# A change to a kernel

A Trainium2 kernel in raw Bass. Each change is traced through the code before it is run; then its result is given, and at the end why.

## The inputs

From the reference program:

~~~python
kernel_name = 'mk_adaln_attn_ffn_d2_seqx_r4_ca2e54'
~~~

The reference program's inputs, by name, type and shape:

~~~text
x: float32 [16, 256, 256]
fside_BxSxS_0: float32 [16, 256, 256]
itok_B_0_5: int32 [16]
itok_B_0_63: int32 [16]
condB_zX: float32 [16]
condB_zY: float32 [16]
condB_zR: float32 [16]
itok_B_0_15: int32 [16]
L0_cond_braak_embed: float32 [6, 256]
L0_attn_w_qkv: float32 [768, 256]
L0_attn_b_qkv: float32 [768]
L0_attn_w_out: float32 [256, 256]
L0_attn_b_out: float32 [256]
L0_cond2_W: float32 [64, 256, 256]
L0_cond2_b: float32 [64, 256]
L0_ffn_w_gate: float32 [704, 256]
L0_ffn_w_up: float32 [704, 256]
L0_ffn_w_down: float32 [256, 704]
L1_attn_g_norm: float32 [256]
L1_attn_W_qkv: float32 [256, 3072]
L1_attn_W_out: float32 [1024, 256]
L1_attn_pm: float32 [2, 16, 16, 64]
L1_cond2_fc1_w: float32 [1024, 256]
L1_cond2_fc1_b: float32 [1024]
L1_cond2_fc2_w: float32 [192, 1024]
L1_cond2_fc2_b: float32 [192]
L1_cond2_experts_w: float32 [16, 64, 1024]
L1_cond2_experts_b: float32 [16, 64]
L1_ffn_w_router: float32 [8, 256]
L1_ffn_W1: float32 [8, 1024, 256]
L1_ffn_b1: float32 [8, 1024]
L1_ffn_W2: float32 [8, 256, 1024]
L1_ffn_b2: float32 [8, 256]
L1_ffn_Ws1: float32 [1024, 256]
L1_ffn_bs1: float32 [1024]
L1_ffn_Ws2: float32 [256, 1024]
L1_ffn_bs2: float32 [256]
~~~

## The kernel

This version passes the check below. Parts that the changes do not touch are left out, as marked.

~~~python
from contextlib import ExitStack
import numpy as np
import concourse.bass as bass
from concourse import mybir
F32 = mybir.dt.float32
BF16 = mybir.dt.bfloat16
F32R = mybir.dt.float32r
U32 = mybir.dt.uint32
I32 = mybir.dt.int32
ALU = mybir.AluOpType
ACT = mybir.ActivationFunctionType
AX = mybir.AxisListType
B = 16
TOK = 4096
FFN = 704
T = 256
NT = (2 * TOK + 8 * (T - 1)) // T
NS = NT * T
SCALE = 1.0 / float(np.sqrt(1 + 2 / 8))
MAGIC = 1.5 * 2.0 ** 22
WORDS = 53200
KEEP = 9280
def flat_tokens(tokens):
    for t in tokens:
        if isinstance(t, list):
            yield from flat_tokens(t)
        else:
            yield t
class Engine:
    def __init__(self, sem):
        self.sem, self.n, self.queue, self.seen = sem, 0, [], {}
    def wait(self, *tokens):
        need = {}
        for sem, v in flat_tokens(tokens):
            need[sem] = max(need.get(sem, 0), v)
        for sem, v in need.items():
            if self.seen.get(sem, 0) < v:
                self.seen[sem] = v
                self.queue.append(lambda e, sem=sem, v=v: e.wait_ge(sem, v))
    def __call__(self, f, *tokens):
        self.wait(*tokens)
        self.n += 1
        self.queue.append(lambda e: f(e).then_inc(self.sem, 1))
        return (self.sem, self.n)
    def quiet(self, f, *tokens):
        self.wait(*tokens)
        self.queue.append(lambda e: f(e))
    @property
    def last(self):
        return (self.sem, self.n)
    def emit(self, e):
        for f in self.queue:
            f(e)
class Landing:
    def __init__(self, sem):
        self.sem, self.n = sem, 0
    def __call__(self, eng, f, *tokens):
        eng.wait(*tokens)
        self.n += 16
        eng.queue.append(lambda e: f(e).then_inc(self.sem, 16))
        return (self.sem, self.n)
    @property
    def last(self):
        return (self.sem, self.n)
class Bank:
    def __init__(self, ap):
        self.ap, self.free = ap, []
def program(nc, a, out):
    with ExitStack() as ctx:
        def sem(name):
            return ctx.enter_context(nc.semaphore(name))
        PE, AC, DV, PO, SP = (Engine(sem(f"s_{n}")) for n in ("pe", "act", "dve", "pool", "sp"))
        engines = (PE, AC, DV, PO, SP)
        keep = ctx.enter_context(nc.sbuf_tensor("keep", [128, KEEP], F32))
        banks = [Bank(ctx.enter_context(nc.psum_tensor(f"bank{i}", [128, 512], F32))) for i in range(8)]
# ... lines 76 to 78 left out
        def land(name):
            x = Landing(sem(name))
            landings.append(x)
            return x
        def shaped(ap, shape):
            if len(shape) == 2:
                ap = ap.rearrange("p (a b) -> p a b", a=shape[0])
            elif len(shape) == 3:
                ap = ap.rearrange("p (a b c) -> p a b c", a=shape[0], b=shape[1])
            return ap
        def alloc(*shape, dt=F32):
            n = int(np.prod(shape))
            words = n if dt in (F32, I32, U32) else (n + 1) // 2
            ap = space["f"][:, top[0]:top[0] + words]
            top[0] += words
            return shaped(ap if dt is F32 else ap.bitcast(dt), shape)
        def alloc_r(*shape):
            n = int(np.prod(shape))
            parts = [space["r"][:, top_r[0] + i * n:top_r[0] + (i + 1) * n] for i in range(2)]
            top_r[0] += 2 * n
            return [shaped(x, shape) for x in parts]
        held = []
        def memory(name, words_r):
            while held:
                held.pop().close()
            held.append(ctx.enter_context(ExitStack()))
            space["f"] = held[0].enter_context(nc.sbuf_tensor(f"arena_{name}", [128, WORDS - KEEP - words_r], F32))
            space["r"] = held[0].enter_context(nc.sbuf_tensor(f"arena_r{name}", [128, words_r], F32R))
            top[0], top_r[0] = 0, 0
        def part(x, f):
            return [f(y) for y in x]
        def scratch(name, shape, dt):
            return nc.dram_tensor(name, shape, dt, kind="Internal").ap()
# ... lines 112 to 121 left out
        X = alloc(B, 2, 256)
        ids = {n: alloc(16, dt=I32) for n in ("stage", "cat", "exp")}
        l_ids, l_x = land("l_ids"), [land(f"l_x{i}") for i in range(4)]
        for n, src in (("stage", "itok5"), ("cat", "itok63"), ("exp", "itok15")):
# ... lines 126 to 146 left out
        LG = alloc(32, 8)
        assert top[0] <= KEEP, top[0]
        def barrier():
            done = [x.last for x in engines if x is not SP] + [x.last for x in landings if x.n]
            for x in engines:
                x.wait(done)
# ... lines 153 to 173 left out
        def run_lanes(make, items, n, offset):
            take_turns([(items[i::n], lambda x, i=i: make(x, i), lambda x, f: True, i * offset) for i in range(n)])
        def mm(outp, lhsT, rhs, start, stop):
            return lambda e: e.matmul(outp, lhsT, rhs, start=start, stop=stop)
        def mask(n):
            return maskb[:, 256 - n:256].rearrange("p (o n) -> p o n", o=1).broadcast_to((128, 2, n))
        def group(outp, pairs, *tokens):
            n = len(pairs)
            for k, (l, r) in enumerate(pairs[:-1]):
                PE.quiet(mm(outp, l, r, k == 0, False), *(tokens if k == 0 else ()))
            l, r = pairs[-1]
            return PE(mm(outp, l, r, n == 1, True), *tokens)
        def group3(outp, pairs, *tokens):
            return group(outp, [x for l, r in pairs for x in ((l[1], r[0]), (l[0], r[1]), (l[0], r[0]))], *tokens)
        def split(dst, src, eng, *tokens):
            if eng is AC:
                t = AC(lambda e: e.activation(dst[0], src, ACT.Copy), *tokens)
            else:
                t = eng(lambda e: e.tensor_copy(dst[0], src), *tokens)
            return DV(lambda e: e.tensor_tensor(dst[1], src, dst[0].bitcast(F32), ALU.subtract), t)
        def transposes(outs_ins, *tokens):
            for k, (o, i) in enumerate(outs_ins):
                f = lambda e, o=o, i=i: e.transpose(o, i, ident[0:i.shape[0], 0:i.shape[0]])
                if k < len(outs_ins) - 1:
                    PE.quiet(f, *(tokens if k == 0 else ()))
                else:
                    return PE(f, *tokens)
        def copy_act(o, i, *tokens):
            return AC(lambda e: e.activation(o, i, ACT.Copy), *tokens)
        def copy_dve(o, i, *tokens):
            return DV(lambda e: e.tensor_copy(o, i), *tokens)
        def tt(eng, o, x, y, op, *tokens):
            return eng(lambda e: e.tensor_tensor(o, x, y, op), *tokens)
        def stt(o, x, s, y, op0, op1, *tokens):
            return DV(lambda e: e.scalar_tensor_tensor(out=o, in0=x, scalar=s, in1=y, op0=op0, op1=op1), *tokens)
        def ts(eng, o, x, s1, s2, op0, op1, *tokens):
            return eng(lambda e: e.tensor_scalar(o, x, s1, s2, op0, op1) if s2 is not None
                       else e.tensor_scalar(o, x, s1, None, op0), *tokens)
        def bc(ap, *shape):
            return ap.broadcast_to(shape)
        def bcast_load(e, dst, src, p=128):
            return e.dma_start(dst, src.broadcast_to((p,) + tuple(src.shape[1:])))
        def load_const(lnd, dst, src, *tokens):
            return lnd(SP, lambda e: e.dma_start(dst, src), *tokens)
        def pick(lnd, idx_ap, hi, dma, *tokens):
            SP.wait(*tokens)
            lnd.n += 16 * len(dma)
            def f(e):
                v = e.value_load(idx_ap, min_val=0, max_val=hi)
                for d in dma:
                    d(e, v).then_inc(lnd.sem, 16)
            SP.queue.append(f)
            return lnd.last
        def quant(*args):
            g = quant_steps(*args)
            while True:
                try:
                    next(g)
                except StopIteration as e:
                    return e.value
        def quant_steps(P, W, src, dst, tmp, *tokens):
            nb = W // 16
            xn, ex, m, rs = tmp
# ... lines 237 to 264 left out
        for dst, src in ((raw0, "w_qkv0"), (w_out0, "w_out0"), (b_qk0, "b_qk0"), (b_out0, "b_out0"),
                         (rot0q, "rot0q"), (rot0k, "rot0k")):
# ... lines 267 to 280 left out
        for dst, src in ((raw, "w_gate"), (raw2, "w_up")):
# ... lines 282 to 289 left out
        for src, dst in ((raw, wgT), (raw2, wuT)):
            for f in range(6):
                P = 128 if f < 5 else 64
# ... lines 293 to 319 left out
        def lane_a(i):
            ff, qp, tE_ = alloc(4, 256), alloc(4, 256), alloc(1536)
            tE = tE_[:, 0:1024].rearrange("p (a b c) -> p a b c", a=2, b=2)
            return {"i": i, "fT": ff[:, 0:2], "f": ff[:, 2:4], "O": ff[:, 0:2], "OT": ff[:, 2:4],
                    "q": qp[:, 0:2], "P": qp[:, 2:4], "QK": qp,
                    "bias": tE_[:, 0:256], "PT": tE_[:, 1024:1536].rearrange("p (a b) -> p a b", a=2), "st": alloc(8), "x1": alloc_r(2, 256),
                    "tE": tE, "R": alloc(4, 2, 256), "V": alloc(2, 256),
                    "Ph": [tE_[:, 384 * n:384 * n + 384].rearrange("p (a b) -> p a b", a=3) for n in range(2)],
                    "PTh": [tE_[:, 768 + 384 * n:1152 + 384 * n].rearrange("p (a b) -> p a b", a=3) for n in range(2)],
                    "mx": alloc(2, 16), "rs": alloc(2, 16),
                    "l_in": land(f"l_in{i}"), "l_rw": land(f"l_rw{i}"), "l_rr": land(f"l_rr{i}"),
                    "banks": banks[2 * i:2 * i + 2], "done": w_done, "r_free": [], "v_free": []}
        a_done = {}
        def batch_a(b, L):
# ... lines 334 to 345 left out
            for st in range(2):
                tS = group(ps[:, st, :], [(L["q"][:, k, st * 128:st * 128 + 128], L["fT"][:, k, :]) for k in range(2)],
                           tq, t_in, B0.free)
            yield
            st8 = L["st"]
            tm = DV(lambda e: e.tensor_reduce(st8[:, 0:2], ps, AX.X, ALU.max, negate=True), tS)
            for st in range(2):
                tE = AC(lambda e, st=st: e.activation(L["P"][:, st, :], ps[:, st, :], ACT.Exp,
# ... lines 354 to 367 left out
            for dt_ in range(2):
                tO = group(po[:, dt_, :], [(L["f"][:, u, dt_ * 128:dt_ * 128 + 128], L["PT"][:, u, :]) for u in range(2)],
                           tc, B0.free)
            tx1 = split(L["x1"], po, AC, tO)
            B0.free = [tx1]
            yield
            trot = []
            for qk in range(2):
                Bk = (B0, B1)[qk]
                pqk = Bk.ap[:, :].rearrange("p (o s) -> p o s", o=2)
                for eo in range(2):
                    c = (qk * 2 + eo) * 128
                    tp = group3(pqk[:, eo, :], [(part(w_qkv0, lambda x: x[:, k, c:c + 128]),
                                                part(L["x1"], lambda x: x[:, k, :])) for k in range(2)],
                               tx1, t_wa, Bk.free)
                yield
                tab = (rot0q, rot0k)[qk]
                r = []
                for eo in range(2):
                    src = pqk[:, eo:eo + 1, :].broadcast_to((128, 2, 256))
                    r.append(stt(L["tE"][:, eo, :, :], src, b_qk0[:, 2 * qk + eo:2 * qk + eo + 1],
                                 tab[:, eo:eo + 2, :], ALU.add, ALU.mult, tp, trot))
                Bk.free = [r[1]]
                ta = tt(DV, L["QK"][:, 2 * qk, :], L["tE"][:, 0, 0, :], L["tE"][:, 1, 0, :], ALU.subtract, r[1])
                tb = tt(DV, L["QK"][:, 2 * qk + 1, :], L["tE"][:, 0, 1, :], L["tE"][:, 1, 1, :], ALU.add, r[1])
                trot = [ta, tb]
            tE_done = trot
            tw = L["l_rw"](SP, lambda e: e.dma_start(d_rot[b], L["QK"]), trot)
            pv = B0.ap[:, :].rearrange("p (s n) -> p s n", s=2)
            for st in range(2):
                tv = group3(pv[:, st, :], [(part(L["x1"], lambda x: x[:, k, st * 128:st * 128 + 128]),
                                           part(w_qkv0, lambda x: x[:, k, 512:768])) for k in range(2)],
                           B0.free)
            for i in range(4):
                for eo in range(2):
                    src = d_rot[b, 32 * i:32 * i + 32].rearrange("(j r) (q e) n -> e r j q n", r=8, e=2)[eo]
                    for qk in range(2):
                        tR = L["l_rr"](SP, lambda e, i=i, eo=eo, src=src, qk=qk: e.dma_start(
                            L["R"][32 * i + 8 * eo:32 * i + 8 * eo + 8, :, qk, :], src[:, :, qk, :]), tw, L["r_free"])
            yield
            bv = b_v0.rearrange("p (o n) -> p o n", o=1).broadcast_to((128, 2, 256))
# ... lines 409 to 413 left out
            def pv_heads():
                h, PTp, w = pend.pop(0)
                cols = slice(16 * h, 16 * h + 16)
                oo = B1.ap[:, :].rearrange("p (s n) -> p s n", s=2)
                PE.quiet(mm(oo[:, 0, cols], PTp[:, 0, :], L["V"][:, 0, cols], True, True), w, tV, B1.free)
                PE.quiet(mm(oo[:, 1, cols], PTp[:, 1, :], L["V"][:, 0, cols], True, False))
                return PE(mm(oo[:, 1, cols], PTp[:, 2, :], L["V"][:, 1, cols], False, True))
            pt_free = [[], []]
            for n in range(16):
# ... lines 423 to 426 left out
                k = L["R"][32 * i:32 * i + 16, h // 4, 1, :]
                PE.quiet(mm(B0.ap[:, 0:384], identb, maskb[:, 128:512], True, False), B0.free, t_const)
                PE.quiet(mm(s0, q[:, 0:128], k[:, 0:128], False, False), tR)
                tS = PE(mm(s1, q[:, 128:256], k, False, True))
                tm0 = DV(lambda e, n=n, s0=s0: e.tensor_reduce(mx[:, 0, n:n + 1], s0, AX.X, ALU.max, negate=True), tS, prev)
                tm1 = DV(lambda e, n=n, s1=s1: e.tensor_reduce(mx[:, 1, n:n + 1], s1, AX.X, ALU.max, negate=True), tS)
                yield
                te0 = AC(lambda e, h=h, n=n, s0=s0, Ph=Ph: e.activation(
# ... lines 435 to 442 left out
                tT = transposes([(B0.ap[:, c * 128:c * 128 + 128], Ph[:, c, :]) for c in range(3)], te1)
                tc = (copy_dve if n % 3 else copy_act)(
                    PTh, B0.ap[:, 0:384].rearrange("p (c t) -> p c t", c=3), tT, pt_free[n % 2], tE_done)
                B0.free = [tc]
# ... lines 447 to 472 left out
        def lane_b():
            h, hq, xn, ex = alloc(FFN), alloc(FFN), alloc(FFN), alloc(FFN)
            return {"Wc": alloc(2, 256), "bc": xn[:, 0:256], "c2": h[:, 0:512], "xq": hq[:, 0:512],
                    "xqT": alloc_r(2, 256), "tq": (xn, ex, alloc(44), alloc(44)), "sg": ex,
                    "h": h, "hq": hq, "hqT": alloc_r(6, 256), "l_in": land("l_inb"),
                    "banks": banks[6:8], "done": w_done}
        def batch_b(b, L):
# ... lines 480 to 504 left out
            for st in range(2):
                for c in range(2):
                    for w, Bk in ((wgT, B0), (wuT, B1)):
# ... lines 508 to 511 left out
                        if w is wgT:
                            ts_ = AC(lambda e, c=c: e.activation(L["sg"][:, c * 352:c * 352 + 352],
                                                                 B0.ap[:, 0:352], ACT.Silu), tg,
                                     (L["sg_free"] if st else [tx, L["tq_done"]]))
                            Bk.free = [ts_]
                        else:
                            th = tt(DV, L["h"][:, c * 352:c * 352 + 352], L["sg"][:, c * 352:c * 352 + 352],
                                    B1.ap[:, 0:352], ALU.mult, tg, ts_)
                            Bk.free = [th]
                    yield
                _, tq = yield from quant_steps(128, FFN, L["h"], L["hq"], L["tq"], th, (L["hq_free"] if st else prev))
                L["sg_free"] = [tq]
                yield
# ... lines 525 to 532 left out
                tc1 = split(part(L["hqT"], lambda x: x[:, 4, st * 128:st * 128 + 128]), B1.ap[:, 0:128], AC, tT)
                tc1 = split(part(L["hqT"], lambda x: x[0:64, 5, st * 128:st * 128 + 128]), B1.ap[0:64, 128:256], AC, tc1)
                B1.free = [tc1]
                yield
            po = B0.ap[:, :].rearrange("p (d s) -> p d s", d=2)
            for d in range(2):
                pairs = [(part(wdT, lambda x: x[:, f, d * 128:d * 128 + 128]), part(L["hqT"], lambda x: x[:, f, :]))
                         for f in range(5)]
                pairs.append((part(wdT, lambda x: x[0:64, 5, d * 128:d * 128 + 128]),
                              part(L["hqT"], lambda x: x[0:64, 5, :])))
                tO = group3(po[:, d, :], pairs, tc0, tc1, B0.free)
            tx1 = tt(DV, xb, po, xb, ALU.add, tO)
            B0.free = [tx1]
            L["done"] = [tx1, tO]
            yield
        la, lb = [lane_a(i) for i in range(3)], lane_b()
        take_turns([(list(range(i, B, 3)), lambda b, L=la[i]: batch_a(b, L), lambda b, f: True, 14 * i)
                    for i in range(3)]
                   + [(list(range(B)), lambda b: batch_b(b, lb), lambda b, f: (b % 3, b) in f, 0)])
        barrier()
        memory("c", 14336)
        l_wc, l_w1 = land("l_wc"), land("l_w1")
        w1 = alloc_r(2, 3072)
        wo1 = alloc(8, 256)
        lap = alloc(2, 256)
        gn = alloc(2)
        rot1q = alloc(3, 256)
        rot1k = alloc(3, 256)
        pmv = alloc(2, 512)
        zs = alloc(4, 16)
        mark_c = top[0]
        raw = alloc(2, 3072)
        for c in range(3):
            load_const(l_w1, raw[:, :, 1024 * c:1024 * c + 1024], a["w1"][:, :, 1024 * c:1024 * c + 1024])
        for dst, src in ((wo1, "wo1"), (lap, "lap"), (gn, "gn"), (rot1q, "rot1q"), (rot1k, "rot1k"),
                         (pmv, "pmv")):
            load_const(l_wc, dst, a[src])
        for i, src in enumerate(("zX", "zY", "zR")):
            l_wc(SP, lambda e, i=i, src=src: bcast_load(e, zs[:, i, :], a[src]))
        t_wc = l_wc.last
        t_z = ts(DV, zs[:, 3, :], zs[:, 2, :], -1.0, None, ALU.mult, None, t_wc)
        for c in range(3):
            t_w1 = split(part(w1, lambda x: x[:, :, 1024 * c:1024 * c + 1024]), raw[:, :, 1024 * c:1024 * c + 1024], AC,
                         l_w1.last)
        top[0] = mark_c
        QK = [{"Q": alloc(4, 2, 256), "K": alloc(8, 2, 144), "xn": alloc_r(2, 256), "free": [t_w1]} for _ in range(2)]
        l_pm = land("l_pm")
        for S in QK:
            for sg in range(2):
                l_pm(SP, lambda e, S=S, sg=sg: e.dma_start(S["K"][:, :, sg, 0:16], a["pmk"]), t_w1)
        FL = {"t": [alloc(2, 256), alloc(2, 256)], "rt": alloc(256), "free": [t_w1]}
        GL = []
        for i in range(2):
            o = alloc(512)
            GL.append({"P": alloc(8, 144), "PT": alloc(8, 128), "PmT": alloc(128), "Pm": o[:, 0:128], "O": o,
                       "V": alloc(1024), "mx": alloc(8), "rs": alloc(16), "p_free": [t_w1], "pt_free": [t_w1],
                       "o_free": [t_w1], "v_free": [t_w1]})
        OT = alloc(8, 256)
        ot_free = [[t_w1]]
        ot_done = {}
        def front(b):
            B0, B1 = banks[0:2]
            S = QK[b % 2]
            y = X[:, b]
            zX, zY, zR, zN = (zs[:, i, b:b + 1] for i in range(4))
            (A_, U), rt = FL["t"], FL["rt"]
            prev = FL["free"]
            ps = B0.ap[:, :].rearrange("p (w s) -> p w s", w=2)
            for w in range(2):
                tl = group(ps[:, w, :], [(lap[:, k, w * 128:w * 128 + 128], y[:, k, :]) for k in range(2)],
                           t_wc, B0.free)
            t1 = ts(DV, A_, y, zN, zR, ALU.mult, ALU.add, t_z, prev)
            t2 = tt(DV, U[:, :, 1:255], y[:, :, 0:254], y[:, :, 2:256], ALU.add, prev)
            t3 = ts(DV, U[:, :, 0:1], y[:, :, 1:2], 2.0, None, ALU.mult, None)
            t4 = ts(DV, U[:, :, 255:256], y[:, :, 254:255], 2.0, None, ALU.mult, None)
            t1 = tt(DV, A_, A_, y, ALU.mult, t1)
            t5 = stt(U, y, -2.0, U, ALU.mult, ALU.add, t2, t3, t4)
            t6 = stt(A_, U, zY, A_, ALU.mult, ALU.add, t5, t1)
            t7 = stt(A_, ps, zX, A_, ALU.mult, ALU.add, t6, tl)
            B0.free = [t7]
            yield
            t8 = AC(lambda e: e.activation(U, A_, ACT.Square), t7)
            t9 = group(B1.ap[:, 0:256], [(ones, U[:, k, :]) for k in range(2)], t8, B1.free)
            yield
            t9 = ts(DV, rt, B1.ap[:, 0:256], 1.0 / 256.0, float(np.finfo(np.float32).eps), ALU.mult, ALU.add, t9)
            B1.free = [t9]
            yield
            t9 = AC(lambda e: e.activation(rt, rt, ACT.Sqrt), t9)
            yield
            t9 = DV(lambda e: e.reciprocal(rt, rt), t9)
            for k in range(2):
                tn = stt(A_[:, k, :], A_[:, k, :], gn[:, k:k + 1], rt, ALU.mult, ALU.mult, t9)
            tn = split(S["xn"], A_, AC, tn, S["free"])
            yield
            used = [tn]
            last = []
            for qk in range(2):
                tab = (rot1q, rot1k)[qk]
                for j in range(4):
                    Bk = (B0, B1)[j % 2]
                    pp = Bk.ap[:, :].rearrange("p (o s) -> p o s", o=2)
                    for eo in range(2):
                        c = qk * 1024 + eo * 512 + j * 128
                        tp = group3(pp[:, eo, :], [(part(w1, lambda x: x[:, k, c:c + 128]),
                                                    part(S["xn"], lambda x: x[:, k, :])) for k in range(2)],
                                    tn, Bk.free)
                    yield
                    ta_, tb_ = FL["t"]
                    x2 = tt(DV, tb_, pp, tab[:, 1:3, :], ALU.mult, tp, used[-1:])
                    x1 = tt(DV, ta_, pp, tab[:, 0:2, :], ALU.mult, used)
                    Bk.free = [x1]
                    if qk == 0:
                        dst = [S["Q"][:, j, eo, :] for eo in range(2)]
                    else:
                        dst = [S["K"][:, 2 * j + eo, :, 16:144] for eo in range(2)]
                        ta_, tb_ = (x.rearrange("p o (g s) -> p o g s", g=2) for x in (ta_, tb_))
                    r1 = tt(DV, dst[0], ta_[:, 0], ta_[:, 1], ALU.subtract, x1, S["free"])
                    r2 = tt(PO, dst[1], tb_[:, 0], tb_[:, 1], ALU.add, x2, S["free"])
                    used = [r1, r2]
                    last = [r1, r2]
            FL["free"] = last
            S["ready"] = last + [tn]
            S["free"] = []
            yield
        def attend(b, sg):
            L, S = GL[sg], QK[b % 2]
            B0, B1, B3 = banks[2 + 3 * sg:5 + 3 * sg]
            sl = slice(sg * 128, sg * 128 + 128)
            mx, rs = L["mx"], L["rs"]
            for c in range(2):
                Bk = (B3, B1)[c]
                tp = group3(Bk.ap[:, :], [(part(S["xn"], lambda x: x[:, k, sl]),
                                           part(w1, lambda x: x[:, k, 2048 + c * 512:2048 + c * 512 + 512]))
                                          for k in range(2)], S["ready"], Bk.free)
                tV = copy_act(L["V"][:, c * 512:c * 512 + 512], Bk.ap[:, :], tp, L["v_free"])
                Bk.free = [tV]
            yield
            for half in range(2):
                tcs = []
                pend = []
                def turn():
                    Bk, pr, te = pend.pop(0)
                    tT = transposes([(Bk.ap[:, n * 128:n * 128 + 128], L["P"][:, 2 * pr + n, 16:144]) for n in range(2)],
                                    te)
                    tc = (copy_dve if pr % 2 else copy_act)(
                        L["PT"][:, 2 * pr:2 * pr + 2, :], Bk.ap[:, 0:256].rearrange("p (h t) -> p h t", h=2), tT,
                        L["pt_free"])
                    Bk.free = [tc]
                    tcs.append(tc)
                for pr in range(4):
                    Bk = (B0, B1)[pr % 2]
                    pp = Bk.ap[:, 0:288].rearrange("p (h t) -> p h t", h=2)
                    heads = [half * 8 + pr, half * 8 + pr + 4]
                    r = slice(32 * pr, 32 * pr + 32)
                    PE.quiet(mm(pp, identb, mask(144), True, False), Bk.free)
                    for hh, h in enumerate(heads):
                        for eo in range(2):
                            tS = PE(mm(pp[:, hh, :], S["Q"][r, h // 4, eo, sl], S["K"][r, h // 4 * 2 + eo, sg, :],
                                       False, hh == 1 and eo == 1), S["ready"], l_pm.last)
                    tm = DV(lambda e, pp=pp, pr=pr: e.tensor_reduce(mx[:, 2 * pr:2 * pr + 2], pp, AX.X, ALU.max,
                                                                    negate=True), tS)
                    yield
                    for hh, h in enumerate(heads):
                        te = AC(lambda e, pp=pp, hh=hh, h=h, pr=pr: e.activation(
                            L["P"][:, 2 * pr + hh, :], pp[:, hh, :], ACT.Exp, bias=mx[:, 2 * pr + hh:2 * pr + hh + 1],
                            scale=1.0, accum_out=rs[:, h:h + 1]), tm, L["p_free"])
                    pend.append((Bk, pr, te))
                    yield
                    if pr >= 1:
                        turn()
                if half == 1:
                    S["free"] = S["free"] + [tS]
                tpm = copy_dve(L["Pm"].rearrange("p (h t) -> p h t", h=8), L["P"][:, :, 0:16], te, L["o_free"])
                tr = DV(lambda e, half=half: e.reciprocal(rs[:, half * 8:half * 8 + 8], rs[:, half * 8:half * 8 + 8]), te)
                yield
                turn()
                tT = transposes([(B0.ap[:, 0:128], L["Pm"])], tpm, B0.free)
                tc = copy_dve(L["PmT"], B0.ap[:, 0:128], tT, L["pt_free"])
                tcs.append(tc)
                B0.free = [tc]
                L["p_free"] = [tT, tpm]
                yield
                PE.quiet(mm(B3.ap[:, :], L["PmT"], pmv[:, half, :], True, False), tcs, B3.free, tV)
                for n in range(8):
                    h = n // 2 + 4 * (n % 2)
                    f = mm(B3.ap[:, 64 * h:64 * h + 64], L["PT"][:, n, :],
                           L["V"][:, (half * 8 + h) * 64:(half * 8 + h) * 64 + 64], False, n == 7)
                    if n < 7:
                        PE.quiet(f)
                    else:
                        tO = PE(f)
                L["pt_free"] = [tO]
                L["v_free"] = [tO]
                yield
                rv = rs[:, half * 8:half * 8 + 8].rearrange("p (h o) -> p h o", o=1).broadcast_to((128, 8, 64))
                tO = tt(DV, L["O"].rearrange("p (h d) -> p h d", d=64),
                        B3.ap[:, :].rearrange("p (h d) -> p h d", d=64), rv, ALU.mult, tO, tr, tT)
                yield
                tT2 = transposes([(B3.ap[:, n * 128:n * 128 + 128], L["O"][:, n * 128:n * 128 + 128])
                                  for n in range(4)], tO)
                L["o_free"] = [tT2]
                tOT = copy_act(OT[:, half * 4:half * 4 + 4, sl], B3.ap[:, :].rearrange("p (f t) -> p f t", f=4),
                               tT2, ot_free[0])
                B3.free = [tOT]
                if half == 0:
                    yield
            ot_done[b, sg] = tOT
            yield
        def back(b):
            y = X[:, b]
            B0, B1 = banks[0:2]
            po = B0.ap[:, :].rearrange("p (d s) -> p d s", d=2)
            for d in range(2):
                tO = group(po[:, d, :], [(wo1[:, f, d * 128:d * 128 + 128], OT[:, f, :]) for f in range(8)],
                           ot_done[b, 0], ot_done[b, 1], B0.free, t_wc)
            ot_free[0] = [tO]
            tx1 = tt(DV, y, po, y, ALU.add, tO)
            B0.free = [tx1]
            yield
        seq = [("f", 0)]
        for b in range(B):
            seq += ([("f", b + 1)] if b + 1 < B else []) + [("b", b)]
        def seq_ready(x, f):
            kind, b = x
            if kind == "f":
                return b < 2 or ((1, b - 2) in f and (2, b - 2) in f)
            return (1, b) in f and (2, b) in f
        take_turns([(seq, lambda x: (front if x[0] == "f" else back)(x[1]), seq_ready, 0),
                    (list(range(B)), lambda b: attend(b, 0), lambda b, f: (0, ("f", b)) in f, 0),
                    (list(range(B)), lambda b: attend(b, 1), lambda b, f: (0, ("f", b)) in f, 4)])
        barrier()
        memory("d", 30720)
        R = X.rearrange("p b s n -> p (b s) n")
        l_wd = land("l_wd")
        f1, f2a, sw1, sw2 = alloc_r(2, 1024), alloc_r(8, 128), alloc_r(2, 1024), alloc_r(8, 256)
        f1b = alloc(8)
        f2b = alloc(2)
# ... lines 770 to 772 left out
        mark_d = top[0]
        for dst, src in ((f1b, "f1b"), (f2b, "f2b"), (sb1, "sb1"), (wr, "wr")):
            load_const(l_wd, dst, a[src])
        l_wd(SP, lambda e: bcast_load(e, sb2, a["sb2"]))
        t_wd = l_wd.last
        t_sb2 = ts(DV, sb2, sb2, SCALE, None, ALU.mult, None, t_wd)
        t_w = []
        for i, (dst, shape, src) in enumerate(((f1, (2, 1024), "f1"), (f2a, (8, 128), "f2a"),
                                               (sw1, (2, 1024), "sw1"), (sw2, (8, 256), "sw2"))):
            raw = alloc(*shape)
            t = load_const(land(f"l_wd{i}"), raw, a[src])
            t_w.append(split(dst, raw, AC, t))
        top[0] = mark_d
        def lane_d(i):
            return {"f2": alloc_r(8, 128), "f2raw": alloc(8, 128), "eb": alloc(1), "h": alloc(4, 256),
                    "x": alloc_r(2, 256), "hr": alloc_r(8, 256), "y": alloc(2, 256),
                    "yr": alloc(2, 256), "l_w": land(f"l_e{i}"), "l_y": land(f"l_y{i}"), "l_f": land(f"l_f{i}"),
                    "banks": banks[4 * i:4 * i + 4], "done": t_w, "new": True}
        def hidden(L, w_, bias, src, fn, t_src, free):
            t_h = []
            for n in range(4):
# ... lines 794 to 800 left out
                for m in range(2):
                    f = 2 * n + m
                    tg = AC(lambda e, Bk=Bk, m=m, f=f, c=c: e.activation(
                        L["h"][:, c + m, :], Bk.ap[:, m * 256:m * 256 + 256], fn, bias=bias[:, f:f + 1]),
                        tp, free, t_h[n - 2] if n > 1 else [])
                Bk.free = [tg]
                t_h.append(split(part(L["hr"], lambda x: x[:, 2 * n:2 * n + 2, :]), L["h"][:, c:c + 2, :], DV,
                                 tg, free))
                yield tp, t_h
        def batch_d(b, L):
# ... lines 811 to 813 left out
            if L["new"]:
                L["new"] = False
                L["l_f"](SP, lambda e: e.dma_start(L["f2raw"][:, :, 0:64], a["f2c"]), prev)
            t_e = pick(L["l_w"], ids["exp"][0:1, b:b + 1], 15,
# ... lines 818 to 822 left out
            for tp, t_h in hidden(L, f1, f1b, L["x"], ACT.Gelu, tx, prev):
                yield
            t_f2 = split(L["f2"], L["f2raw"], DV, t_e, L["l_f"].last, prev)
            pr = B3.ap[:, :].rearrange("p (s n) -> p s n", s=2)
            tT = transposes([(pr[:, st, k * 128:k * 128 + 128], x[:, k, st * 128:st * 128 + 128])
                             for st in range(2) for k in range(2)], B3.free)
            sb = sb2.rearrange("p (o n) -> p o n", o=1).broadcast_to((128, 2, 256))
            tR = tt(DV, R[:, 2 * b:2 * b + 2, :], pr, sb, ALU.add, tT, tx, t_sb2)
            B3.free = [tR]
            py = B2.ap[:, :].rearrange("p (o s) -> p o s", o=2)
            PE.wait(B2.free)
            t0 = group3(py[:, 0, :], [(part(f2a, lambda x: x[:, k, :]), part(L["hr"], lambda x: x[:, k, :]))
                                      for k in range(8)], t_h[3])
# ... lines 836 to 842 left out
            yield
            tT = transposes([(pr[:, st, k * 128:k * 128 + 128], L["y"][:, k, st * 128:st * 128 + 128])
                             for st in range(2) for k in range(2)], ty, B3.free)
            tyr = copy_act(L["yr"], pr, tT, L["l_y"].last)
            B3.free = [tyr]
            L["l_y"](SP, lambda e: e.dma_start(d_y[b * 256:b * 256 + 256, :].rearrange("(s p) n -> p s n", p=128),
# ... lines 849 to 856 left out
            for st in range(2):
                ts_ = group3(pr[:, st, :], [(part(L["hr"], lambda x: x[:, k, st * 128:st * 128 + 128]),
                                             part(sw2, lambda x: x[:, k, :])) for k in range(8)],
                             t_h[3], B3.free)
            tR = stt(R[:, 2 * b:2 * b + 2, :], pr, SCALE, R[:, 2 * b:2 * b + 2, :], ALU.mult, ALU.add, ts_, tR)
            B3.free = [tR]
            L["done"] = [tR, ts_, tl, ty2, t_h[3]]
# ... lines 864 to 873 left out
        G = alloc(2, 32)
# ... lines 875 to 889 left out
        l_z, l_s, l_i = land("l_z"), land("l_s"), land("l_i")
        tz = PO(lambda e: e.memset(zi, 0))
        tz = l_z(SP, lambda e: e.dma_start(d_idx.rearrange("(p c) o -> p (c o)", p=128), zi), tz)
        PO(lambda e: e.iota(tid, pattern=[[128, 32]], base=0, channel_multiplier=1))
        tio = PO(lambda e: e.iota(ti, pattern=[[T, NT]], base=0, channel_multiplier=0,
                                  allow_small_or_imprecise_dtypes=True))
        for j in range(32):
# ... lines 897 to 903 left out
        flat = lambda x: x.rearrange("p j e -> p (j e)")
        tr_ = PE(mm(banks[0].ap[:, 0:256], upper, flat(Mm), True, True), tM)
        tt_ = PE(mm(banks[1].ap[:, 0:256], ones, flat(Mm), True, True))
        t = copy_dve(flat(tot), banks[1].ap[:, 0:256], tt_)
        cur, oth = tot, s_a
        tc = t
        first = True
        for s in (1, 2, 4, 8, 16):
            a1 = tt(DV, oth[:, s:32, :], cur[:, s:32, :], cur[:, 0:32 - s, :], ALU.add, tc)
            tc = copy_dve(oth[:, 0:s, :], cur[:, 0:s, :], a1)
            cur, oth = oth, (s_b if oth is s_a else s_a)
        incl = cur
        tp = ts(DV, pad, incl[:, 31, :], float(T - 1), None, ALU.add, None, tc)
# ... lines 917 to 921 left out
        for s in (1, 2, 4):
            a1 = tt(DV, oth[:, s:8], cur[:, s:8], cur[:, 0:8 - s], ALU.add, tp)
            tp = copy_dve(oth[:, 0:s], cur[:, 0:s], a1)
            cur, oth = oth, (e2_ if oth is e1_ else e1_)
        ends = cur
        tb = tt(DV, base, ends, pad, ALU.subtract, tp)
        t = tt(DV, pos, incl, tot, ALU.subtract, tc)
        t = tt(DV, flat(pos), flat(pos), banks[0].ap[:, 0:256], ALU.add, t, tr_)
        t = tt(DV, pos, pos, base.rearrange("p (o e) -> p o e", o=1).broadcast_to((128, 32, 8)), ALU.add, t, tb)
# ... lines 931 to 938 left out
        t_eid = copy_dve(eid, eidf, t)
        t = tt(DV, gt, LG, M8[:, :, 0:1].broadcast_to((128, 32, 8)), ALU.subtract, tM)
        t = AC(lambda e: e.activation(gt, gt, ACT.Exp), t)
        t = DV(lambda e: e.tensor_reduce(gs, gt, AX.X, ALU.add), t)
        tg = DV(lambda e: e.reciprocal(gs, gs), t)
        t = tt(DV, G[:, 1, :], M8[:, :, 1], M8[:, :, 0], ALU.subtract, tM)
        t = AC(lambda e: e.activation(G[:, 1, :], G[:, 1, :], ACT.Exp), t)
        t = stt(G[:, 1, :], G[:, 1, :], SCALE, gs, ALU.mult, ALU.mult, t, tg)
        t_G = ts(DV, G[:, 0, :], gs, SCALE, None, ALU.mult, None, tg)
        PO.wait([tz, t_sl, tio])
        for j in range(32):
            for k in range(2):
                ts_ = l_s(PO, lambda e, j=j, k=k: e.indirect_dma_start(
                    out=d_idx, out_offset=bass.IndirectOffsetOnAxis(ap=sli[:, k, j:j + 1].bitcast(U32), axis=0),
                    in_=tid[:, j:j + 1], in_offset=None))
# ... lines 954 to 958 left out
        for i in range(2):
            slots.append({"raw1": alloc(2, 1024), "raw2": alloc(8, 256), "w1": alloc_r(2, 1024), "w2": alloc_r(8, 256),
                          "b1": alloc(8), "b2": alloc(256), "x": [alloc(256) for _ in range(T // 128)],
                          "xT": alloc_r(2, T), "h": alloc(4, T), "hr": alloc_r(8, T),
                          "o": alloc(T // 128, 256), "l_w": land(f"l_mw{i}"), "l_b": land(f"l_mb{i}"),
                          "l_x": land(f"l_mx{i}"), "l_o": land(f"l_mo{i}"), "banks": banks[4 * i:4 * i + 4],
                          "raw_free": [], "w1_free": [], "w2_free": [], "b_free": [], "x_free": [], "h_free": []})
        def load_weights(n):
            L = slots[n % 2]
            L["t_raw"] = pick(L["l_w"], eid[0:1, n:n + 1], 7, [
                lambda e, v: e.dma_start(L["raw1"], a["ew1"][bass.ds(v, 1)].rearrange("a p k n -> p (a k) n")),
                lambda e, v: e.dma_start(L["raw2"], a["ew2"][bass.ds(v, 1)].rearrange("a p k n -> p (a k) n"))],
                L["raw_free"], t_eid)
        def load_tokens(n):
            L = slots[n % 2]
            L["t_b"] = pick(L["l_b"], eid[0:1, n:n + 1], 7, [
                lambda e, v: e.dma_start(L["b1"], a["eb1"][bass.ds(v, 1)].rearrange("a p n -> p (a n)")),
                lambda e, v: bcast_load(e, L["b2"], a["eb2"][bass.ds(v, 1), :])], L["b_free"], t_eid)
            for c in range(T // 128):
                L["t_x"] = L["l_x"](PO, lambda e, c=c: e.indirect_dma_start(
                    out=L["x"][c], out_offset=None, in_=d_y,
                    in_offset=bass.IndirectOffsetOnAxis(ap=ixs[:, n * (T // 128) + c:n * (T // 128) + c + 1].bitcast(U32),
                                                        axis=0)), L["x_free"], t_ix)
        def expert_tile(n, lane):
            L = slots[n % 2]
# ... lines 984 to 987 left out
            L["x_free"] = [tT]
            t_w1 = split(L["w1"], L["raw1"], AC, L["t_raw"], L["w1_free"])
            tx = split(L["xT"], pt, DV, tT, L["w1_free"])
            B2.free = [tx]
            yield
            for n4, (tp, t_h) in enumerate(hidden(L, L["w1"], L["b1"], L["xT"], ACT.Gelu_apprx_tanh,
                                                  [t_w1, tx, L["t_b"]], L["h_free"])):
                if n4 == 0:
                    t_w2 = split(L["w2"], L["raw2"], AC, L["w2_free"])
                    L["raw_free"] = [t_w1, t_w2]
                    if n + 2 < NT:
                        load_weights(n + 2)
                yield
            L["w1_free"] = [tp]
            pr = B3.ap[:, :].rearrange("p (s n) -> p s n", s=2)
            for st in range(2):
                tO = group3(pr[:, st, :], [(part(L["hr"], lambda x: x[:, k, st * 128:st * 128 + 128]),
                                            part(L["w2"], lambda x: x[:, k, :])) for k in range(8)],
                            t_h[3], t_w2, B3.free)
            bv = L["b2"].rearrange("p (o n) -> p o n", o=1).broadcast_to((128, 2, 256))
            to = tt(DV, L["o"], pr, bv, ALU.add, tO, L["l_o"].last)
            B3.free = [to]
            L["w2_free"], L["h_free"], L["b_free"] = [tO], [tO, t_h[3]], [to, t_h[3]]
# ... lines 1011 to 1017 left out
        run_lanes(expert_tile, list(range(NT)), 2, 3)
        done = [L["l_o"].last for L in slots] + [L["raw_free"] for L in slots]
        top[0] = mark_e
        cb = [{"r": [alloc(256) for _ in range(2)], "l": land(f"l_c{i}"), "o": land(f"l_co{i}"), "free": []}
              for i in range(4)]
        for j in range(32):
            C = cb[j % 4]
            for k in range(2):
                t = C["l"](PO, lambda e, k=k, j=j, C=C: e.indirect_dma_start(
                    out=C["r"][k], out_offset=None, in_=d_ys,
                    in_offset=bass.IndirectOffsetOnAxis(ap=sli[:, k, j:j + 1].bitcast(U32), axis=0)),
# ... lines 1029 to 1033 left out
        for x in landings:
            if x.n:
                SP.wait(x.last)
        block = ctx.enter_context(nc.Block())
        @block.sync
        def _(e):
            SP.emit(e)
        @block.scalar
        def _(e):
            AC.emit(e)
        @block.vector
        def _(e):
            DV.emit(e)
        @block.gpsimd
        def _(e):
            PO.emit(e)
        @block.tensor
        def _(e):
            PE.emit(e)
def tables(dh, order, scale):
    inv = (1.0 / 10000.0 ** (np.arange(0, dh, 2, dtype=np.float32) / np.float32(dh))).astype(np.float32)
    ang = (np.arange(256, dtype=np.float32)[None, :] * inv[order][:, None]).astype(np.float32)
    c, s = np.cos(ang).astype(np.float32), np.sin(ang).astype(np.float32)
    return np.ascontiguousarray(np.stack([c, s, c], 1) * np.float32(scale))
def kernel(**inputs):
    import concourse.bacc as bacc
    from concourse.bass_utils import run_bass_kernel_spmd
    g = {n: np.asarray(v) for n, v in inputs.items()}
    def T2(w):
        return w.reshape(-1, 128, w.shape[-1]).transpose(1, 0, 2)
    A = {}
    A["xT"] = g["x"].transpose(0, 2, 1).reshape(B, 2, 128, 256).transpose(2, 0, 1, 3)
    f = g["fside_BxSxS_0"]
    A["fT"] = f.transpose(0, 2, 1).reshape(B, 2, 128, 256).transpose(0, 2, 1, 3)
    A["f"] = f.reshape(B, 2, 128, 256).transpose(0, 2, 1, 3)
    for n, s in (("itok5", "itok_B_0_5"), ("itok63", "itok_B_0_63"), ("itok15", "itok_B_0_15"),
                 ("zX", "condB_zX"), ("zY", "condB_zY"), ("zR", "condB_zR")):
        A[n] = g[s].reshape(1, B)
    A["embed"] = g["L0_cond_braak_embed"]
    i_, j_, r_ = np.meshgrid(np.arange(4), np.arange(4), np.arange(8), indexing="ij")
    ev = ((4 * j_ + i_) * 16 + 2 * r_).ravel()
    cols = np.concatenate([ev, ev + 1, 256 + ev, 257 + ev, np.arange(512, 768)])
    A["w_qkv0"] = T2(g["L0_attn_w_qkv"].T[:, cols])
    bq = g["L0_attn_b_qkv"]
    A["b_qk0"] = bq[cols[:512]].reshape(4, 128).T
    A["b_v0"] = bq[512:].reshape(1, 256)
    A["w_out0"] = T2(g["L0_attn_w_out"].T)
    A["b_out0"] = g["L0_attn_b_out"].reshape(2, 128).T
    A["rot0q"], A["rot0k"] = tables(16, r_.ravel(), 0.25), tables(16, r_.ravel(), 1.0)
    A["W_cat"], A["b_cat"] = g["L0_cond2_W"], g["L0_cond2_b"]
    A["w_gate"], A["w_up"], A["w_down"] = g["L0_ffn_w_gate"], g["L0_ffn_w_up"], g["L0_ffn_w_down"]
    lap = np.zeros((256, 256), np.float32)
    for w in range(256):
        lap[w, w] -= 2.0
        lap[w, 1 if w == 0 else w - 1] += 1.0
        lap[w, 254 if w == 255 else w + 1] += 1.0
    A["lap"] = T2(np.ascontiguousarray(lap.T))
    A["gn"] = g["L1_attn_g_norm"].reshape(2, 128).T
    ev = (np.arange(16)[:, None] * 64 + 2 * np.arange(32)[None, :]).ravel()
    cols = np.concatenate([ev, ev + 1, 1024 + ev, 1025 + ev, np.arange(2048, 3072)])
    A["w1"] = T2(g["L1_attn_W_qkv"][:, cols])
    A["wo1"] = T2(g["L1_attn_W_out"])
    fr = np.tile(np.arange(32), 4)
    A["rot1q"], A["rot1k"] = tables(64, fr, 0.125), tables(64, fr, 1.0)
    pm = g["L1_attn_pm"]
    pmk = np.zeros((128, 8, 16), np.float32)
    pmv = np.zeros((128, 2, 512), np.float32)
    for h in range(16):
        j, i = divmod(h, 4)
        for eo in range(2):
            pmk[32 * i:32 * i + 32, 2 * j + eo, :] = pm[0, h][:, eo::2].T
        n = 2 * i + j % 2
        pmv[16 * n:16 * n + 16, h // 8, 64 * (h % 8):64 * (h % 8) + 64] = pm[1, h]
    A["pmk"], A["pmv"] = pmk, pmv
    A["f1"] = T2(g["L1_cond2_fc1_w"].T)
    A["f1b"] = g["L1_cond2_fc1_b"].reshape(8, 128).T
    f2 = T2(g["L1_cond2_fc2_w"].T)
    A["f2a"], A["f2c"] = f2[:, :, 0:128], f2[:, :, 128:192]
    fb = np.zeros((128, 2), np.float32)
    fb[:, 0] = g["L1_cond2_fc2_b"][0:128]
    fb[0:64, 1] = g["L1_cond2_fc2_b"][128:192]
    A["f2b"] = fb
    A["ew"] = g["L1_cond2_experts_w"].transpose(0, 2, 1).reshape(16, 8, 128, 64).transpose(0, 2, 1, 3)
    A["eb"] = g["L1_cond2_experts_b"]
    A["sw1"] = T2(g["L1_ffn_Ws1"].T)
    A["sb1"] = g["L1_ffn_bs1"].reshape(8, 128).T
    A["sw2"] = T2(g["L1_ffn_Ws2"].T)
    A["sb2"] = g["L1_ffn_bs2"].reshape(1, 256)
    A["wr"] = T2(g["L1_ffn_w_router"].T)
    A["ew1"] = g["L1_ffn_W1"].transpose(0, 2, 1).reshape(8, 2, 128, 1024).transpose(0, 2, 1, 3)
    A["eb1"] = g["L1_ffn_b1"].reshape(8, 8, 128).transpose(0, 2, 1)
    A["ew2"] = g["L1_ffn_W2"].transpose(0, 2, 1).reshape(8, 8, 128, 256).transpose(0, 2, 1, 3)
    A["eb2"] = g["L1_ffn_b2"]
    nc = bacc.Bacc("TRN2", target_bir_lowering=False, num_devices=1)
    arrays, aps = {}, {}
    for n, v in A.items():
        v = np.ascontiguousarray(v)
        arrays[f"in_{n}"] = v
        aps[n] = nc.dram_tensor(f"in_{n}", v.shape, mybir.dt.from_np(v.dtype), kind="ExternalInput").ap()
    out = nc.dram_tensor("out_0", (TOK, 256), F32, kind="ExternalOutput").ap()
    program(nc, aps, out)
    r = run_bass_kernel_spmd(nc, [arrays], core_ids=[0])
    return r.results[0]["out_0"].reshape(B, 256, 256)
~~~

## The check

Each version is built for the chip and then run in the instruction-level simulator with its race detector on. The run must end, and the outputs must be finite and agree with the reference within bounds. A version can fail by a data race, a semaphore race, a deadlock, NaN or inf, wrong values, a read of memory that it has not written, or a refusal by the build. The simulator fills memory that was never written with NaN and refuses most reads of bytes that still belong to an earlier tile.

## Change 1, to the kernel above

~~~diff
--- before.py
+++ after.py
@@ -575,9 +575,10 @@
             t_w1 = split(part(w1, lambda x: x[:, :, 1024 * c:1024 * c + 1024]), raw[:, :, 1024 * c:1024 * c + 1024], AC,
                          l_w1.last)
         top[0] = mark_c
-        QK = [{"Q": alloc(4, 2, 256), "K": alloc(8, 2, 144), "xn": alloc_r(2, 256), "free": [t_w1]} for _ in range(2)]
+        QK = [{"Q": alloc(16, 256), "K": alloc(8, 2, 144), "xn": alloc_r(2, 256), "free": [t_w1]} for _ in range(2)]
         l_pm = land("l_pm")
         for S in QK:
+            S["free"] = [t_w1, PO(lambda e, S=S: e.memset(S["Q"], 0.0), t_w1)]
             for sg in range(2):
                 l_pm(SP, lambda e, S=S, sg=sg: e.dma_start(S["K"][:, :, sg, 0:16], a["pmk"]), t_w1)
         FL = {"t": [alloc(2, 256), alloc(2, 256)], "rt": alloc(256), "free": [t_w1]}
@@ -641,13 +642,15 @@
                     x2 = tt(DV, tb_, pp, tab[:, 1:3, :], ALU.mult, tp, used[-1:])
                     x1 = tt(DV, ta_, pp, tab[:, 0:2, :], ALU.mult, used)
                     Bk.free = [x1]
-                    if qk == 0:
-                        dst = [S["Q"][:, j, eo, :] for eo in range(2)]
-                    else:
-                        dst = [S["K"][:, 2 * j + eo, :, 16:144] for eo in range(2)]
-                        ta_, tb_ = (x.rearrange("p o (g s) -> p o g s", g=2) for x in (ta_, tb_))
-                    r1 = tt(DV, dst[0], ta_[:, 0], ta_[:, 1], ALU.subtract, x1, S["free"])
-                    r2 = tt(PO, dst[1], tb_[:, 0], tb_[:, 1], ALU.add, x2, S["free"])
+                    for i in range(4 if qk == 0 else 2):
+                        w = 32 if qk == 0 else 64
+                        pair, at = (2 * j + i // 2, 32 * (i % 2)) if qk == 0 else (2 * j + i, 0)
+                        src = slice(w * i, w * i + w)
+                        de, do = (S["Q"][at + o:at + o + w, 4 * j + i, :] if qk == 0 else
+                                  S["K"][o:o + w, pair, :, 16:144] for o in (0, 64))
+                        te_, to_ = ((x if qk == 0 else x.rearrange("p o (g s) -> p o g s", g=2)) for x in (ta_, tb_))
+                        r1 = tt(DV, de, te_[src, 0], te_[src, 1], ALU.subtract, x1, S["free"])
+                        r2 = tt(PO, do, to_[src, 0], to_[src, 1], ALU.add, x2, S["free"], PO.last)
                     used = [r1, r2]
                     last = [r1, r2]
             FL["free"] = last
@@ -683,12 +686,10 @@
                     Bk = (B0, B1)[pr % 2]
                     pp = Bk.ap[:, 0:288].rearrange("p (h t) -> p h t", h=2)
                     heads = [half * 8 + pr, half * 8 + pr + 4]
-                    r = slice(32 * pr, 32 * pr + 32)
                     PE.quiet(mm(pp, identb, mask(144), True, False), Bk.free)
                     for hh, h in enumerate(heads):
-                        for eo in range(2):
-                            tS = PE(mm(pp[:, hh, :], S["Q"][r, h // 4, eo, sl], S["K"][r, h // 4 * 2 + eo, sg, :],
-                                       False, hh == 1 and eo == 1), S["ready"], l_pm.last)
+                        tS = PE(mm(pp[:, hh, :], S["Q"][:, h, sl], S["K"][:, h // 2, sg, :], False, hh == 1),
+                                S["ready"], l_pm.last)
                     tm = DV(lambda e, pp=pp, pr=pr: e.tensor_reduce(mx[:, 2 * pr:2 * pr + 2], pp, AX.X, ALU.max,
                                                                     negate=True), tS)
                     yield
@@ -1101,7 +1102,8 @@
     for h in range(16):
         j, i = divmod(h, 4)
         for eo in range(2):
-            pmk[32 * i:32 * i + 32, 2 * j + eo, :] = pm[0, h][:, eo::2].T
+            r = 64 * eo + 32 * (h % 2)
+            pmk[r:r + 32, h // 2, :] = pm[0, h][:, eo::2].T
         n = 2 * i + j % 2
         pmv[16 * n:16 * n + 16, h // 8, 64 * (h % 8):64 * (h % 8) + 64] = pm[1, h]
     A["pmk"], A["pmv"] = pmk, pmv
~~~

### Trace

1. The hunks, in order.
 - Phase c: `"Q": alloc(4, 2, 256)` becomes `alloc(16, 256)`. Each `S["free"]` becomes `[t_w1, PO(... memset(S["Q"], 0.0), t_w1)]`.
 - `front`: one `r1`/`r2` pair per `j` becomes four (Q) or two (K) pairs on partition slices. `r2` gains the token `PO.last`.
 - `attend`: two 32-row matmuls per head become one 128-row matmul `S["Q"][:, h, sl]` × `S["K"][:, h // 2, sg, :]`; `r` is removed.
 - Host: `pmk` rows and column index become `r = 64*eo + 32*(h % 2)` and `h // 2`.

2. Space in the float arena. The limit is 53200 - 9280 - 14336 = 29584 words.
 - Below `mark_c`: wo1 2048, lap 512, gn 2, rot1q 768, rot1k 768, pmv 1024, zs 64, which is 5186.
 - QK: (4096 + 2304)·2 = 12800. FL: 512 + 512 + 256 = 1280.
 - GL: (1152 + 1024 + 128 + 512 + 1024 + 8 + 16)·2 = 7728. OT: 2048.
 - The sum is 29042 words, or 116168 bytes of 118336, so 2168 bytes remain. The F32R arena is untouched: 12288 + 2·1024 = 14336, exactly full as before.

3. Does the memset overwrite `raw` while it is still read? `raw` occupies words 5186 to 11330 and Q[0] occupies 5186 to 9282. The memset waits on `t_w1`, the DV token of the c = 2 split. That DV subtraction waits on the AC copy of c = 2, and the earlier AC and DV reads lie ahead on the same FIFO queues. Q[1] begins at 11586, past `raw`. `barrier()` precedes the new arena. The lambda binds `S=S`, so each slot clears its own buffer.

4. The head layout, traced for Q. The columns `c = eo*512 + j*128` put head 4j+i on projection partitions 32i to 32i+31.
 - j = 0, i = 0: `src` 0:32, `at` 0, `de` rows 0:32, `do` rows 64:96, slot 0.
 - j = 1, i = 3: `src` 96:128, `at` 32, `de` rows 32:64, `do` rows 96:128, slot 7.
 - j = 3, i = 3: the same rows, slot 15.
 So head h holds its even half at 32·(h%2) and its odd half 64 higher. The first component of `pair, at` is unused for Q.

5. The layout for K, with `w = 64`.
 - j = 0, i = 0: `src` 0:64 holds heads 0 and 1, pair 0, even half to rows 0:64 and odd half to rows 64:128.
 - j = 1, i = 1: `src` 64:128 holds heads 6 and 7, pair 3.
 - j = 3, i = 1: heads 14 and 15, pair 7.
 Within a pair, head h has its even half at 32·(h%2), matching Q, and `h // 2` in `attend` gives the same pair. The shapes agree: Q has [32, 256] on all three operands. K has [64, 2, 128] from `te_[src, 0]` after the `g` rearrangement and [64, 2, 128] from `16:144`.

6. Does the 128-row contraction pull in the other head? For head 5, `S["Q"][:, 5, sl]` is nonzero at rows 32:64 and 96:128 only. Rows 0:32 and 64:96 are zero from the memset, and no later trip writes them, because the slot index fixes `at`. K's other rows are finite: tokens 16:144 come from step 5 and tokens 0:16 from the full [128, 8, 16] `pmk` DMA. Zero times finite adds nothing.

7. `pmk` on the host: h = 5 gives rows 32:64 for eo 0 and 96:128 for eo 1, column 2. That agrees with step 5. The 16 heads by two halves fill all 128·8 entries once. `pmv` keeps its own `n = 2*i + j % 2`, and the order of P (`2*pr + hh` for h = half·8 + pr + 4·hh) is unchanged.

8. Are the partition-shifted operands legal? Each instruction's two inputs start on the same partition, `te_[src, 0]` and `te_[src, 1]`, so the cross-quadrant hang in the Trainium skill's Vector page does not apply. Starts are multiples of 32: 32-row pieces at 0, 32, 64, 96, and 64-row pieces at 0 and 64. Outputs start in other quadrants than inputs. That page models such instructions as held, not refused. For the Pool engine with an output offset from its inputs, the Trainium skill does not state a ban; this remains the residual doubt. All Pool operands are SBUF.

9. Pool ordering. The Trainium skill's GPSIMD page says consecutive Pool instructions are no barrier between the Q7 cores, and a shifted write crosses cores. The memset of Q and a later `r2` into Q rows 64:128 are thus a write-after-write needing a wait. `r2` carries `S["free"]`, which holds the memset token, and also `PO.last`. `PO.last` is evaluated before the call raises `n`, so it names the previous instruction and cannot wait on itself.

10. The DV side: `r1` writes Q rows 0:64, which the memset also touched. `r1` waits on `S["free"]`, hence on the memset, before its first write. DV and PO then write disjoint halves, rows 0:64 and 64:128.

11. Reuse of `ta_` and `tb_`. The next `x2` waits on `used[-1:]`, the last `r2`. Since every `r2` waits on its predecessor, all four Pool reads of `tb_` are complete. `x1` rewrites `ta_` after the last `r1`, with earlier DV reads ahead on a FIFO engine whose count has reached that value. On trip 1, `used` is `[tn]`, and `FL["free"]`, taken from `last`, covers the prior `front`.

12. Does PE see everything? `S["ready"] = last + [tn]` has the final `r1` and `r2`. The Pool chain and the DV count cover the earlier pieces. The memset's count lies below `r2`'s on the same semaphore. `l_pm.last` covers the prefix tokens. PE waits before the first Q/K matmul; the mask matmul ahead of it reads neither.

13. Reuse across batches. `front` ends with `S["free"] = []`, then each `attend` appends its last `tS`. `seq_ready` requires both attends of b-2 before `front(b)`, so PE's final reads of Q and K are waited for. Dropping the memset token after batch 0 or 1 costs nothing, because its wait has been met.

14. PSUM and accumulation. The mask matmul keeps `start=True`; the two head matmuls use `start=False`, and `stop` falls on `hh == 1`. The bank, columns and `tm` wait on `tS` are as before. A full 128-row operand starts at partition 0 on both sides, so no row tiles share the bank now.

15. Cycles: the memsets wait only on `t_w1` and earlier work, and `PO.last` points backward in PO's own queue. No yield was added or removed; `take_turns` is left out, and nothing here depends on its changed behaviour.

16. Weighing. No fault was found. The riskiest new access is the Pool write of `do` across cores onto memset bytes, closed by `x2, S["free"], PO.last`. What remains is whether the builder takes Pool operands shifted between quadrants. The forecast is that the version passes.

Verdict before the run: it passes the check (chance of passing: 85 in 100).

### Result

The version passed the check.

## Why change 1 passed

A near version failed with a data race:

~~~text
RaceCondition: Serialization hazard (Pool instruction with Q7 core 4 writing SBUF partitions 64-79 then Pool instruction with Q7 core 0 writing SBUF partitions 64-79): the earlier instruction is Pool instruction #16 and engine Pool is only synchronized with Pool instructions through #15 when the current instruction issues; two Q7 cores both reading, or both writing, the same 16 SBUF partitions at the same time can corrupt data and hang the Pool engine (seen on trn2 hardware). Make the Pool engine wait for the earlier instruction's completion before it issues the current one.
Earlier instruction:
[cut]
~~~

From that version to this one:

~~~diff
--- before.py
+++ after.py
@@ -651,5 +651,5 @@
                         te_, to_ = ((x if qk == 0 else x.rearrange("p o (g s) -> p o g s", g=2)) for x in (ta_, tb_))
                         r1 = tt(DV, de, te_[src, 0], te_[src, 1], ALU.subtract, x1, S["free"])
-                        r2 = tt(PO, do, to_[src, 0], to_[src, 1], ALU.add, x2, S["free"])
+                        r2 = tt(PO, do, to_[src, 0], to_[src, 1], ALU.add, x2, S["free"], PO.last)
                     used = [r1, r2]
                     last = [r1, r2]
~~~

The likeliest place to break is the first `r2` in `front(0)`. The setup loop queues two Pool memsets in a row, one per `S["Q"]`. Each starts at partition 0, so core 4 writes partitions 64-79. The first `r2` writes `S["Q"][64:96, 0, :]`, whose start partition is 64, so core 0 writes partitions 64-79. For this `S`, `S["free"]` names only the first memset; the second fills the other slot's `Q`, different bytes in the same partitions.

The near version's `r2` waited on `x2, S["free"]` alone. Its message has core 4 and then core 0 writing 64-79, Pool synchronized through #15 and the earlier instruction #16. That likely means #15 is the first memset and #16 the second; the message does not name them. Every printed `r2` output starts at 64 or 96 and spans at most 64 rows, so no `r2` can put core 4 on 64-79.

`PO.last` makes each `r2` wait for the previous Pool instruction, the second memset included. It also makes the K pieces (core 2 on 96-111) wait for the Q pieces (core 0 on 96-111), a pair already ordered through `x2`, which waits on `used[-1:]`.

The deciding rule comes from the message: two cores writing the same 16 partitions need a wait, whatever the bytes. The GPSIMD page supplies that consecutive Pool instructions are no barrier. Before the change, `r2` spanned all partitions from 0, so each core kept its own.

The trace in hindsight. The forecast was right. Step 9 looked in the right place: the first `r2`, whose core 0 writes the partitions that core 4 wrote in the second memset, needs a wait for that memset, and `PO.last` supplies it. Step 8 is false where it says that outputs start in other quadrants than inputs: that holds for only half of the pieces (`r1` for Q with i = 0 reads and writes rows 0:32, for one), and the Vector page's held rule compares an instruction's starts with those of earlier instructions, not its output with its own inputs. Nothing in the result rests on it. Step 9's reason was narrower than the rule, however: steps 9 and 16 speak of memset bytes in the same `Q`, which `S["free"]` alone covers, while the near version likely failed on the other slot's memset, in the same partitions but other bytes. The space sum of 29042 words recounts correctly. The pass settles step 8's doubt whether the builder accepts Pool outputs shifted between quadrants; a chip run of it is not run. Step 15 mentions the left-out `take_turns` without resting on its body.

To carry over. When Pool instructions begin to start at different partitions, check each against every earlier Pool instruction not yet known complete, for different cores both reading or both writing the same 16 partitions, even in different buffers, and find the wait or explicit drain that covers the earlier one.
